# A change to a kernel

A Trainium2 kernel in raw Bass. Each change is traced through the code before it is run; then its result is given, and at the end why.

## The kernel

This version passes the check below. Parts that the changes do not touch are left out, as marked.

~~~python
from contextlib import ExitStack
import concourse.bass as bass
from concourse import mybir
ALU = mybir.AluOpType
ACT = mybir.ActivationFunctionType
F32 = mybir.dt.float32
F32R = mybir.dt.float32r
BF16 = mybir.dt.bfloat16
I32 = mybir.dt.int32
U32 = mybir.dt.uint32
U8 = mybir.dt.uint8
AX = mybir.AxisListType
P = 128
GT = 512
ET = 256
PASSES = ((0, 0), (0, 1), (1, 0))
MASKED = -1e30
class Chain:
    def __init__(self, eng, sem):
        self.eng, self.sem, self.base, self.k = eng, sem, 0, 0
    def on(self, eng):
        self.eng = eng
        return self
    def link(self, ins):
        self.k += 1
        ins.then_inc(self.sem, 1)
        self.eng.wait_ge(self.sem, self.base + self.k)
def adaln_block(nc, d, out):
    T, D = d["x"].shape
    B = d["cond"].shape[0]
    S = T // B
    C = d["cond"].shape[1]
    NT, KC, G = T // P, D // P, T // GT
    TG = GT // P
    NB = NT // B
    E1, _, M1 = d["W1"].shape
    MC = M1 // P
# ... lines 38 to 40 left out
    E2, _, H2 = d["w_gate"].shape
# ... lines 42 to 46 left out
    QT = S // P
    with ExitStack() as ctx:
        def sem(name):
            return ctx.enter_context(nc.semaphore(name))
        def sb(name, shape, dt=F32):
            return ctx.enter_context(nc.sbuf_tensor(name, shape, dt))
        psum = ctx.enter_context(nc.psum_tensor("psum", [P, 8, GT], F32))
        ps = [psum[:, i, :] for i in range(8)]
        ident = sb("ident", [P, P])
        act_hi = sb("act_hi", [P, KC, T], F32R)
        act_lo = sb("act_lo", [P, KC, T], F32R)
        actT = (act_hi, act_lo)
# ... lines 59 to 62 left out
        y_rows = nc.dram_tensor("y_rows", [LONG, D], F32, kind="Internal").ap()
        top2 = sb("top2", [P, NT, 8])
        place = sb("place", [P, NT, 2], U32)
        tiles = sb("tiles", [P, 3, E1], I32)
        dve_chain = Chain(None, sem("dve_chain"))
        turned, hi_done, lo_done = sem("tr_turned"), sem("tr_hi"), sem("tr_lo")
# ... lines 69 to 103 stand in the diff
            chain.eng.wait_ge(act_ack, n_done)
            chain.link(chain.eng.reciprocal(tmp, tmp))
        def stage_gate1():
            def sem(name):
                gate_sems.append(nc.alloc_semaphore(name=name))
                return gate_sems[-1]
            loaded, tok_in, w_in = [sem(f"g1_xT{g}") for g in range(G)], sem("g1_x"), sem("g1_w")
            idn = sem("g1_ident")
            wready, asplit = sem("g1_wready"), sem("g1_split")
            sq, logit, cbias = sem("g1_sq"), sem("g1_logit"), sem("g1_cbias")
            filled, selected, ranked, placed, scattered = (sem(f"g1_{x}") for x in (
                "filled", "selected", "ranked", "placed", "scattered"))
            root_in, root, ein, eout = sem("g1_rootin"), sem("g1_root"), sem("g1_ein"), sem("g1_eout")
            with ExitStack() as st:
                def sbl(name, shape, dt=F32):
                    return st.enter_context(nc.sbuf_tensor(name, shape, dt))
                xT = sbl("g1_xTraw", [P, KC, T])
                xk = sbl("g1_xtok", [P, NT, D])
                junk = sbl("g1_junk", [P, D])
# ... lines 123 to 127 left out
                cT, cTb = sbl("g1_cT", [C, B]), sbl("g1_cTb", [C, B, P])
                ss, r = sbl("g1_ss", [P, NT]), sbl("g1_r", [P, NT])
                bb = sbl("g1_bias", [P, B, E1])
                z, w8 = sbl("g1_z", [P, NT, E1]), sbl("g1_w8", [P, NT, E1])
                mx, sm = sbl("g1_mx", [P, NT]), sbl("g1_sm", [P, NT])
                top = top2
# ... lines 134 to 162 left out
                def _(pool):
                    pool.memset(ident[:, :], 0.0).then_inc(idn, 1)
                    pool.wait_ge(idn, 1)
                    pool.affine_select(out=ident[:, :], in_=ident[:, :], compare_op=ALU.not_equal, fill=1.0,
                                       base=0, pattern=[[-1, P]], channel_multiplier=1).then_inc(idn, 1)
# ... lines 168 to 176 left out
                    pool.affine_select(out=tri[:, :], in_=tri[:, :], compare_op=ALU.is_gt, fill=0.0,
                                       base=0, pattern=[[1, P]], channel_multiplier=-1).then_inc(idn, 1)
                    pool.affine_select(out=tri8[:, :, :], in_=tri8[:, :, :], compare_op=ALU.is_gt, fill=0.0,
                                       base=0, pattern=[[1, E1], [-1, E1]], channel_multiplier=0).then_inc(idn, 1)
# ... lines 181 to 190 left out
                def _(act):
                    act.dma_start(xk[:, :, :], x_tok).then_inc(tok_in, 16)
                    act.wait_ge(tok_in, 16)
                    for i in range(NT):
                        if i:
                            act.wait_ge(sq, i)
                        act.activation(junk[:, :], xk[:, i, :], ACT.Square,
                                       accum_out=ss[:, i:i + 1]).then_inc(sq, 1)
# ... lines 199 to 310 left out
                def sbl(name, shape, dt=F32):
                    return st.enter_context(nc.sbuf_tensor(name, shape, dt))
# ... lines 313 to 480 left out
                    def hi(n, c):
                        h = (h1, h2)[c // (CP // 2)]
                        k = 2 * (c % (CP // 2))
                        dve.wait_ge(evac, (n + 1) * CH + 2 * c + 2)
                        dve.tensor_copy(h[0][:, k:k + 2, :], u[:, c, :, :]).then_inc(h_hi, 1)
# ... lines 486 to 513 left out
        def weights_split(dve, ch, pairs, done):
            for raw, hi, lo in pairs:
                ch.link(dve.tensor_copy(hi, raw))
                dve.tensor_tensor(lo, raw, hi, ALU.subtract).then_inc(done, 1)
        def norm_root(chain, req, var_ap, tmp, eps, scale=1.0):
            chain.eng.tensor_scalar(tmp, var_ap, scale, eps, ALU.mult, ALU.add).then_inc(req, 1)
# ... lines 520 to 531 left out
                def sbl(name, shape, dt=F32):
                    return st.enter_context(nc.sbuf_tensor(name, shape, dt))
# ... lines 534 to 580 left out
                def _(sp):
                    sp.dma_start(raw[:, :, :], d["Wqkv"].rearrange("(k p) n -> p k n", p=P)).then_inc(w_in, 16)
                    sp.dma_start(bq[:, :], d["bq_cols"]).then_inc(w_in, 16)
                    sp.dma_start(bkv[:, :], d["bqkv"][D:3 * D].partition_broadcast(P)).then_inc(w_in, 16)
                    for n, name in enumerate(("g1", "be1")):
                        sp.dma_start(gb[:, n, :], d[name].partition_broadcast(P)).then_inc(gin, 16)
                    for n, name in enumerate(("Wg", "Wu")):
                        sp.dma_start(ff_raw[n][:, :, :], d[name].rearrange("(k p) n -> p k n", p=P)).then_inc(ff_in[n], 16)
# ... lines 589 to 600 left out
                    def turn(kind, g):
                        pe.wait_ge((summed, normed)[kind == "r"], g + 1)
                        for k in range(KC):
                            bank = take((kind, g * KC + k))
                            for j in range(TG):
                                last = pe.transpose(bank[:, j * P:(j + 1) * P],
                                                    y[:, g * TG + j, k * P:(k + 1) * P], ident[:, :])
                            last.then_inc(turned, 1)
# ... lines 609 to 676 left out
                    def hi(n):
                        k, sl = split_at(n)
                        act.wait_ge(turned, n0 + n + 1)
                        act.activation(act_hi[:, k, sl], turned_bank(n), ACT.Copy).then_inc(hi_done, 1)
# ... lines 681 to 744 left out
                    def lo(n):
                        k, sl = split_at(n)
                        dve.wait_ge(hi_done, n0 + n + 1)
                        dve.tensor_tensor(act_lo[:, k, sl], turned_bank(n), act_hi[:, k, sl],
                                          ALU.subtract).then_inc(lo_done, 1)
# ... lines 750 to 801 left out
                    def norm(g):
                        norm_group(ch, y, g, mv, rstd, root, g + 1)
                        gain_group(ch, y, g, gb[:, 0, :], group_rows(gb[:, 1, :])).then_inc(normed, 1)
# ... lines 805 to 843 left out
        def group_rows(row):
            return row.unsqueeze(1).to_broadcast([P, TG, D])
# ... lines 846 to 858 left out
        def stage_feed_forward(raw, raw_in):
            d_in, wsp, gin, bin_, padded = (sem(f"ff_{x}") for x in ("din", "wsplit", "gin", "bin", "padded"))
            xin, biased, xbiased = [sem(f"ff_x{g}") for g in range(G)], sem("ff_biased"), sem("ff_xbiased")
            hps, sil, h32d, hhi, hsp = (sem(f"ff_{x}") for x in ("hps", "silu", "h32", "hhi", "hsplit"))
            ops, used, rreq, root, normed = (sem(f"ff_{x}") for x in ("ops", "used", "rreq", "root", "normed"))
            n0 = turns_done[0]
            turns_done[0] += KC * G
            with ExitStack() as st:
                def sbl(name, shape, dt=F32):
                    return st.enter_context(nc.sbuf_tensor(name, shape, dt))
# ... lines 869 to 940 left out
                    def hi(g):
                        sl = slice(g * GT, (g + 1) * GT)
                        for k in range(KC):
                            act.wait_ge(turned, n0 + g * KC + k + 1)
                            act.activation(act_hi[:, k, sl], ps[6 + k % 2], ACT.Copy).then_inc(hi_done, 1)
# ... lines 946 to 965 left out
                def _(pool):
# ... lines 967 to 969 left out
                    for s in range(NS):
# ... lines 971 to 974 left out
                        if m in (1, 3):
                            sl = slice(g * TG, (g + 1) * TG)
# ... lines 977 to 983 left out
                def _(dve):
# ... lines 985 to 1005 left out
                    def lo(g):
                        sl = slice(g * GT, (g + 1) * GT)
                        for k in range(KC):
                            dve.wait_ge(hi_done, n0 + g * KC + k + 1)
                            dve.tensor_tensor(act_lo[:, k, sl], ps[6 + k % 2], act_hi[:, k, sl],
                                              ALU.subtract).then_inc(lo_done, 1)
                    def add(g):
# ... lines 1013 to 1023 left out
                        sl = slice(g * TG, (g + 1) * TG)
                        norm_root(ch, rreq, mv[:, sl, 1], rstd[:, sl], 1e-5)
                    def gain(g):
                        dve.wait_ge(xbiased, g + 1)
                        gain_group(ch, y, g, gb[:, 0, :], xk[:, g * TG:(g + 1) * TG, :]).then_inc(normed, 1)
                    for s in range(NS):
# ... lines 1030 to 1035 left out
                        if g and m == 0:
                            if g >= 2:
                                lo(g - 2)
                            add(g - 1)
                            hidden(s)
                        if g and m == 3:
                            norm_group(ch, y, g - 1, mv, rstd, root, g)
                        if g and m == 4:
                            gain(g - 1)
                    lo(G - 2)
                    add(G - 1)
# ... lines 1047 to 1053 stand in the diff
            with ExitStack() as st:
                def sbl(name, shape, dt=F32):
                    return st.enter_context(nc.sbuf_tensor(name, shape, dt))
                raw = sbl("pj_raw", [P, 3, KC, D])
                w = [sbl(f"pj_w{h}", [P, 3, KC, D], F32R) for h in "hl"]
                m32 = sbl("pj_m32", [P, QT, S // 4], I32)
                m8 = m32[:, :, :].bitcast(U8)
                free = sbl("pj_free", [P, QT, QT])
# ... lines 1062 to 1067 left out
                def _(sp):
                    for n, name in enumerate(("WqT", "WkT", "WvT")):
                        sp.dma_start(raw[:, n, :, :], d[name].rearrange("(k p) n -> p k n", p=P)).then_inc(w_in, 16)
                    sp.dma_start(m32[:, :, :], d["mask"].rearrange("(q p) t -> p q t", p=P)).then_inc(m_in, 16)
                @block.gpsimd
                def _(pool):
                    pool.memset(one[:, :], 1.0).then_inc(cset, 1)
                    pool.iota(rank[:, :], pattern=[[1, QT]], base=0, channel_multiplier=0,
                              allow_small_or_imprecise_dtypes=True).then_inc(cset, 1)
                @block.tensor
                def _(pe):
                    u = 0
                    for n in range(2):
                        pe.wait_ge(wsp, n + 1)
# ... lines 1082 to 1103 left out
                def _(act):
                    for u in range(2 * KC * G):
                        m, g = u // G % KC, u % G
                        dst = (qp, kT)[u // (KC * G)][0]
                        act.wait_ge(qps, u + 1)
                        act.activation(dst[:, m, g * GT:(g + 1) * GT], ps[u % 4][:, :], ACT.Copy).then_inc(qhi, 1)
                    for i in range(NT):
                        act.wait_ge(vps, i + 1)
                        act.activation(v_tok[:, i, :], ps[4 + i % 3][:, 0:D], ACT.Copy).then_inc(vev, 1)
                @block.vector
                def _(dve):
# ... lines 1115 to 1118 left out
                    for u in range(2 * KC * G):
                        m, g = u // G % KC, u % G
                        hi, lo = (qp, kT)[u // (KC * G)]
                        sl = slice(g * GT, (g + 1) * GT)
                        dve.wait_ge(qhi, u + 1)
                        dve.tensor_tensor(lo[:, m, sl], ps[u % 4][:, :], hi[:, m, sl], ALU.subtract).then_inc(qlo, 1)
                    dve.wait_ge(m_in, 16)
                    dve.tensor_scalar(mbias[:, :, :], m8, MASKED, None, ALU.mult).then_inc(mready, 1)
# ... lines 1127 to 1139 left out
                    ch.link(dve.tensor_copy(n_live[:, :], nl[:, :]))
                    dve.wait_ge(cset, 2)
                    ch.link(dve.tensor_scalar(rb[:, :], lv[:, :], 1000.0, -900.0, ALU.mult, ALU.add))
                    ch.link(dve.tensor_tensor(rb[:, :], rb[:, :], rank[:, :], ALU.subtract))
                    ch.link(dve.max(srt[:, :], rb[:, :]))
                    ch.link(dve.tensor_scalar(srt[:, :], srt[:, :], -1.0, 100.0, ALU.mult, ALU.add))
                    ch.link(dve.tensor_scalar(rb[:, :], srt[:, :], float(QT), None, ALU.is_lt))
# ... lines 1147 to 1153 stand in the diff
             ptps, ptev, pvps, scaled, added, fin) = (sem(f"at_{x}") for x in names)
            with ExitStack() as st:
                def sbl(name, shape, dt=F32):
                    return st.enter_context(nc.sbuf_tensor(name, shape, dt))
                hm = sbl("at_hm", [P, HC])
                ones = sbl("at_ones", [P, HC])
                assert KC * T == B * KC * HC * P
                kb = [v[:, :, :].rearrange("p k t -> p (k t)").rearrange("p (b c h t) -> p b c h t", b=B, c=KC, h=HC)
                      for v in actT]
# ... lines 1163 to 1174 left out
                HB = GT // P
                SCALE = float(HD) ** -0.5
                scr = lambda s: psum[:, 2 * (s % 2):2 * (s % 2) + 2, :].rearrange("p b (h t) -> p (b h) t", t=P)
                ptb = psum[:, 4:6, :].rearrange("p b (h t) -> p (b h) t", t=P)
                at = lambda s: (s // NSTEP, (s % NSTEP) // KC, s % KC)
                hs = lambda c: slice(c * HC, (c + 1) * HC)
                def key_tile(eng, part, b, c, jt):
                    return eng.tensor_tensor(
# ... lines 1183 to 1188 stand in the diff
                    pe.nop().then_inc(ptps, 2)
                    def scores(j, s):
                        b, u, c = at(s)
                        step = j * NS + s
                        if s % NSTEP < KC:
                            pe.wait_ge(kb_hi, (j * B + b) * KC + c + 1)
                            pe.wait_ge(kb_lo, (j * B + b) * KC + c + 1)
# ... lines 1196 to 1252 left out
                def _(pool):
# ... lines 1254 to 1268 left out
                    def scale(j, s):
# ... lines 1270 to 1303 left out
                def _(dve):
# ... lines 1305 to 1317 left out
                    with dve.Fori(0, n) as j:
# ... lines 1319 to 1323 left out
                        for s in range(NS):
# ... lines 1325 to 1338 left out
                            dve.tensor_tensor(pn[:, s % 2, 0:NP].rearrange("p (h t) -> p h t", t=P), scr(s),
                                              mn[:, s % 2, :].unsqueeze(2).to_broadcast([P, HC, P]),
                                              ALU.subtract).then_inc(sub, 1)
# ... lines 1342 to 1344 left out
                    dve.reciprocal(rc[:, :, :], acc[:, :, :, :, HD].rearrange("p b u h -> p (b u) h")).then_inc(fin, 1)
                    dve.wait_ge(fin, 1)
                    for b in range(B):
                        last = dve.tensor_tensor(rc[:, b * QT:(b + 1) * QT, :], rc[:, b * QT:(b + 1) * QT, :],
                                                 pen[:, :].unsqueeze(2).to_broadcast([P, QT, NH]), ALU.add)
                    last.then_inc(fin, 1)
                    dve.wait_ge(fin, 2)
                    for i in range(B * QT):
# ... lines 1353 to 1489 stand in the diff
                        last = dve.max(top[:, i, :], sc[:, i, :])
                    ch.link(last)
# ... lines 1492 to 1534 stand in the diff
                                     d[name].rearrange("(c p) n -> p c n", p=P)).then_inc(win[0], 16)
                    o_tok = out.rearrange("(i p) d -> p i d", p=P)
                    for g in range(G):
                        sp.wait_ge(used, (E2 * G + g + 1) * TG + 4)
                        sp.dma_start(o_tok[:, g * TG:(g + 1) * TG, :], y[:, g * TG:(g + 1) * TG, :]).then_inc(stored, 16)
                    sp.wait_ge(stored, 16 * G)
                @block.tensor
                def _(pe):
                    def up(s, step, e):
                        par, g = (s // G) % 2, s % G
                        if g == 0:
                            pe.wait_ge(wsp, e + 1)
                        for v, (o, bank) in enumerate(((0, ps[s % 2]), (OU, ps[2 + s % 2]))):
                            pe.wait_ge((sil, h32d)[v], step + 1)
# ... lines 1549 to 1552 left out
                            last.then_inc(hps, 1)
                    def down(s, step):
                        par = (s // G) % 2
                        pe.wait_ge(hsp, step + 1)
                        for j in range(TG):
                            pe.wait_ge(used, step * TG + j + 1)
# ... lines 1559 to 1583 left out
                def _(act):
                    act.nop().then_inc(sil, 2)
                    def body(s, step, *_):
                        if s is None:
                            return
                        act.wait_ge(hps, 2 * step + 1)
                        act.wait_ge(h32d, step + 1)
                        act.activation(sl_sb[:, s % 2, :], ps[s % 2][:, :], ACT.Silu).then_inc(sil, 1)
                    hidden_steps(act, body)
                @block.gpsimd
                def _(pool):
                    def body(s, step, *_):
                        if s is None:
                            return
                        pool.wait_ge(hhi, step + 1)
                        pool.tensor_tensor(hh[1][:, s % HS, :], h32[:, s % 2, :], hh[0][:, s % HS, :],
                                           ALU.subtract).then_inc(hsp, 1)
                    hidden_steps(pool, body)
                @block.vector
                def _(dve):
                    dve.nop().then_inc(h32d, 2)
                    dve.nop().then_inc(used, 4)
                    def split(par, loads, ch):
                        dve.wait_ge(win[par], 48 * loads)
# ... lines 1608 to 1615 stand in the diff
                            dve.wait_ge(hps, 2 * step + 2)
                            if out_s is not None:
                                dve.wait_ge(hsp, step - 1)
                            dve.tensor_tensor(h32[:, s % 2, :], ps[2 + s % 2][:, :], sl_sb[:, s % 2, :],
                                              ALU.mult).then_inc(h32d, 1)
                            dve.wait_ge(h32d, step + 3)
                            dve.tensor_copy(hh[0][:, s % HS, :], h32[:, s % 2, :]).then_inc(hhi, 1)
                        if out_s is not None:
                            g = out_s % G
                            first = (step - LAG) * TG
                            for j in range(TG):
                                i = g * TG + j
                                dve.wait_ge(ops, first + j + 1)
                                dve.wait_ge(used, first + 1)
                                dve.scalar_tensor_tensor(out=y[:, i, :], in0=ps[4 + j][:, 0:D],
                                                         scalar=comb[:, i, bass.ds(2 * t + out_s // G, 1)],
                                                         in1=y[:, i, :], op0=ALU.mult, op1=ALU.add).then_inc(used, 1)
                            if g == G - 1 and s is not None:
                                par = out_s // G
                                if not (last_turn and par):
                                    chains[par].base, chains[par].k = t + 1, 0
                                    split(par, t + 2, chains[par])
                    hidden_steps(dve, body)
        stage_gate1()
        stage_experts1()
        qp = [sb(f"qp{h}", [P, KC, T], F32R) for h in "hl"]
        with ExitStack() as st:
            ff_raw = [st.enter_context(nc.sbuf_tensor(f"ff_raw{n}", [P, KC, F], F32)) for n in range(2)]
            ff_in = [sem(f"ff_in{n}") for n in range(2)]
# ... lines 1645 to 1650 stand in the diff
            kT = [sbm(f"kT{h}", [P, KC, T], F32R) for h in "hl"]
# ... lines 1652 to 1665 stand in the diff
    from concourse import mybir as mb
    from concourse.bass_utils import run_bass_kernel_spmd as run
    a = {k: np.asarray(v) for k, v in inputs.items()}
    x = a["x"]
    arrays = {
        "x": x.reshape(-1, x.shape[-1]), "xT": x.reshape(-1, x.shape[-1]).T,
        "cond": a["cond_256"], "condT": a["cond_256"].T, "mask": a["mask_SxS_bk1"].view(np.int32),
# ... lines 1673 to 1700 left out
~~~

## The check

Each version is built for the chip and then run in the instruction-level simulator with its race detector on. The run must end, and the outputs must be finite and agree with the reference within bounds. A version can fail by a data race, a semaphore race, a deadlock, NaN or inf, wrong values, a read of memory that it has not written, or a refusal by the build. The simulator fills memory that was never written with NaN and refuses most reads of bytes that still belong to an earlier tile. The race detector takes semaphore waits and drains, with what follows from them, as order. Queue order serves between TensorE's matmuls and transposes, except in the row-tile case below; on another engine it does not order a compute instruction's write after an earlier compute instruction's read, whatever the distance. It also counts as data races, when nothing orders them, two engines on one PSUM bank and 32-partition quadrant, reads included; two matmuls from different row tiles of one tiling mode into one bank and quadrant; and two Pool instructions in which different Q7 cores both read or both write the same 16 partitions, the cores being counted from each operand's start partition. A wait on an engine's compute instruction covers its earlier compute instructions. Most reads of SBUF or PSUM bytes last written under another tensor's name are refused, padding included.

## Change 1, to the kernel above

~~~diff
--- before.py
+++ after.py
@@ -69,35 +69,6 @@
         turns_done = [0]
         gate_sems = []
         x_tok = d["x"].rearrange("(i p) d -> p i d", p=P)
-        def transpose_stage(src):
-            n0 = turns_done[0]
-            turns_done[0] += KC * G
-            with nc.Block() as block:
-                @block.tensor
-                def _(pe):
-                    for u in range(KC * G):
-                        k, g = u % KC, u // KC
-                        if u >= 4:
-                            pe.wait_ge(lo_done, n0 + u - 3)
-                        for j in range(TG):
-                            t = pe.transpose(ps[u % 4][:, j * P:(j + 1) * P],
-                                             src[:, g * TG + j, k * P:(k + 1) * P], ident[:, :])
-                        t.then_inc(turned, 1)
-                @block.scalar
-                def _(act):
-                    for u in range(KC * G):
-                        k, g = u % KC, u // KC
-                        act.wait_ge(turned, n0 + u + 1)
-                        act.activation(act_hi[:, k, g * GT:(g + 1) * GT], ps[u % 4][:, :],
-                                       ACT.Copy).then_inc(hi_done, 1)
-                @block.vector
-                def _(dve):
-                    for u in range(KC * G):
-                        k, g = u % KC, u // KC
-                        sl = slice(g * GT, (g + 1) * GT)
-                        dve.wait_ge(hi_done, n0 + u + 1)
-                        dve.tensor_tensor(act_lo[:, k, sl], ps[u % 4][:, :], act_hi[:, k, sl],
-                                          ALU.subtract).then_inc(lo_done, 1)
         def norm_rows(chain, act_req, act_ack, n_done, var_ap, tmp, eps, scale=1.0):
             chain.link(chain.eng.tensor_scalar(tmp, var_ap, scale, eps, ALU.mult, ALU.add))
             chain.eng.tensor_copy(tmp, tmp).then_inc(act_req, 1)
@@ -1047,7 +1018,7 @@
                     norm_group(ch, y, G - 1, mv, rstd, root, G)
                     gain(G - 1)
                     lo(G - 1)
-        def stage_project(kT, v_tok, n_live, live_at, mbias, pen, onesb, identb):
+        def stage_project(kT, v_tok, n_live, live_at, mbias, pen, identb):
             w_in, wsp = sem("pj_win"), sem("pj_wsplit")
             qps, qhi, qlo, vps, vev = (sem(f"pj_{x}") for x in ("qps", "qhi", "qlo", "vps", "vev"))
             m_in, cnt_in, cnt_ps, mready, cset = (sem(f"pj_{x}") for x in ("min", "cntin", "cntps", "mready", "cset"))
@@ -1147,7 +1118,7 @@
                     ch.link(dve.tensor_tensor(srt[:, :], srt[:, :], rb[:, :], ALU.mult))
                     ch.link(dve.tensor_copy(live_at[:, :], srt[:, :]))
                     dve.wait_ge(mready, 1)
-        def stage_attention(kT, v_tok, n_live, live_at, mbias, pen, identb):
+        def stage_attention(kT, v_tok, n_live, live_at, mbias, pen, identb, load_ahead):
             names = ("init", "kbhi", "kblo", "vb", "mb", "sps", "red", "mnew", "diff", "moved", "sub", "pex",
                      "ptps", "ptev", "pvps", "scaled", "added", "fin")
             (init, kb_hi, kb_lo, vb_set, mb_set, sps, red, mnew, diff, moved, sub, pex,
@@ -1183,6 +1154,9 @@
                         kb[part][:, b, c, :, :],
                         kT[part][:, c, bass.ds(b * S + jt * P, P)].unsqueeze(1).to_broadcast([P, HC, P]),
                         hm[:, :].unsqueeze(2).to_broadcast([P, HC, P]), ALU.mult)
+                @block.sync
+                def _(sp):
+                    load_ahead(sp)
                 @block.tensor
                 def _(pe):
                     n = nc.tensor.value_load(n_live[0:1, 0:1], min_val=1, max_val=QT)
@@ -1353,137 +1327,175 @@
                         dve.tensor_tensor(v_tok[:, i, :].rearrange("p (h e) -> p h e", e=HD),
                                           acc[:, i // QT, i % QT, :, 0:HD],
                                           rc[:, i, :].unsqueeze(2).to_broadcast([P, NH, HD]), ALU.mult)
-        def stage_condition(xc, comb, E2):
-            names = ("win", "wsp", "cin", "sil", "csb", "mod", "ops", "used", "sq", "req", "ack")
-            w_in, wsp, cin, sil, csb, modp, ops, used, sq, req, ack = (sem(f"cd_{x}") for x in names)
+        def stage_condition(xc, comb, pre, loaded, e2_raw, e2_w, e2_in, e2_split):
+            raw, wc, cT, bc, rs, gw = pre
+            names = ("sil", "csb", "mod", "wsp", "ops", "copied", "sq", "rreq", "root", "normed", "sq2",
+                     "rturned", "rhi", "rlo", "gsq", "groot", "gnormed", "gps", "gsp", "lps", "zin", "zout", "root2")
+            (sil, csb, modp, wsp, ops, copied, sq, rreq, root, normed, sq2,
+             rturned, rhi, rlo, gsq, groot, gnormed, gps, gsp, lps, zin, zout, root2) = (sem(f"cd_{x}") for x in names)
+            n0 = turns_done[0]
+            turns_done[0] += KC * G
             with ExitStack() as st:
                 def sbl(name, shape, dt=F32):
                     return st.enter_context(nc.sbuf_tensor(name, shape, dt))
-                raw = sbl("cd_raw", [P, KC, D])
                 w = [sbl(f"cd_w{h}", [P, KC, D], F32R) for h in "hl"]
-                wc, cT = sbl("cd_wc", [C, 2 * D]), sbl("cd_cT", [C, B])
-                cb = sbl("cd_cb", [C, B, P])
-                bc, rs = sbl("cd_bc", [P, 2 * D]), sbl("cd_rs", [P, D])
-                mod = sbl("cd_mod", [P, B, 2 * D])
-                ss, r = sbl("cd_ss", [P, NT]), sbl("cd_r", [P, NT])
-                junk = sbl("cd_junk", [P, D])
+                cb, mod = sbl("cd_cb", [C, B, P]), sbl("cd_mod", [P, B, 2 * D])
+                ss, r, ss2 = sbl("cd_ss", [P, NT]), sbl("cd_r", [P, NT]), sbl("cd_ss2", [P, NT])
+                junk = sbl("cd_junk", [P, 2, 2, D])
+                gj, gn = sbl("cd_gj", [E2, D]), sbl("cd_gn", [E2, 1])
+                gT = [sbl(f"cd_gT{h}", [P, KC, E2], F32R) for h in "hl"]
+                z, sc, rep = sbl("cd_z", [P, NT, E2]), sbl("cd_sc", [P, NT, E2]), sbl("cd_rep", [P, NT, E2])
+                top, sm = sbl("cd_top", [P, NT, 8]), sbl("cd_sm", [P, NT])
                 block = st.enter_context(nc.Block())
-                @block.sync
-                def _(sp):
-                    sp.dma_start(raw[:, :, :], d["WoT"].rearrange("(k p) n -> p k n", p=P)).then_inc(w_in, 16)
-                    sp.dma_start(wc[:, :], d["WcT"]).then_inc(cin, 16)
-                    sp.dma_start(cT[:, :], d["condT"]).then_inc(cin, 16)
-                    sp.dma_start(bc[:, :], d["bc"].partition_broadcast(P)).then_inc(cin, 16)
-                    sp.dma_start(rs[:, :], d["rms_scale"].partition_broadcast(P)).then_inc(cin, 16)
+                tiles_of = lambda g: range(g * TG, (g + 1) * TG)
                 @block.tensor
                 def _(pe):
+                    def turn(g, first_bank, done, free, n):
+                        for k in range(KC):
+                            if g:
+                                pe.wait_ge(free, n + (g - 1) * KC + k + 1)
+                            for j in range(TG):
+                                last = pe.transpose(ps[first_bank + k % 2][:, j * P:(j + 1) * P],
+                                                    xc[:, g * TG + j, k * P:(k + 1) * P], ident[:, :])
+                            last.then_inc(done, 1)
+                    def product(g):
+                        pe.wait_ge(lo_done, n0 + (g + 1) * KC)
+                        for i in tiles_of(g):
+                            if i >= 2:
+                                pe.wait_ge(copied, i - 1)
+                            for n, (k, (a, b)) in enumerate((k, p) for k in range(KC) for p in PASSES):
+                                last = pe.matmul(ps[2 + i % 2][:, 0:D], actT[a][:, k, i * P:(i + 1) * P],
+                                                 w[b][:, k, :], start=n == 0, stop=n == 3 * KC - 1)
+                            last.then_inc(ops, 1)
+                    def logits(g):
+                        pe.wait_ge(rlo, (g + 1) * KC)
+                        for i in tiles_of(g):
+                            for n, (k, (a, b)) in enumerate((k, p) for k in range(KC) for p in PASSES):
+                                last = pe.matmul(ps[7][:, i * E2:(i + 1) * E2], actT[a][:, k, i * P:(i + 1) * P],
+                                                 gT[b][:, k, :], start=n == 0, stop=n == 3 * KC - 1)
+                        last.then_inc(lps, 1)
+                    def turn_result(g):
+                        pe.wait_ge(normed, g + 1)
+                        turn(g, 4, rturned, rlo, 0)
+                    turn(0, 0, turned, lo_done, n0)
                     pe.wait_ge(csb, 1)
                     for b in range(B):
-                        pe.matmul(ps[4 + b][:, :], cb[:, b, :], wc[:, :], start=True, stop=True).then_inc(modp, 1)
+                        pe.matmul(ps[6 + b], cb[:, b, :], wc[:, :], start=True, stop=True).then_inc(modp, 1)
                     pe.wait_ge(wsp, 1)
-                    for i in range(NT):
-                        if i >= 4:
-                            pe.wait_ge(used, i - 3)
-                        for n, (k, (a, b)) in enumerate((k, p) for k in range(KC) for p in PASSES):
-                            last = pe.matmul(ps[i % 4][:, 0:D], actT[a][:, k, i * P:(i + 1) * P],
-                                             w[b][:, k, :], start=n == 0, stop=n == 3 * KC - 1)
-                        last.then_inc(ops, 1)
+                    for g in range(G + 1):
+                        if g + 1 < G:
+                            turn(g + 1, 0, turned, lo_done, n0)
+                        if g < G:
+                            product(g)
+                        if g == 0:
+                            pe.wait_ge(gnormed, 1)
+                            pe.wait_ge(normed, 1)
+                            for k in range(KC):
+                                last = pe.transpose(ps[6][:, k * E2:(k + 1) * E2], gw[:, k * P:(k + 1) * P],
+                                                    ident[0:E2, 0:E2])
+                            last.then_inc(gps, 1)
+                            pe.wait_ge(gsp, 1)
+                        else:
+                            turn_result(g - 1)
+                            logits(g - 1)
                 @block.scalar
                 def _(act):
-                    act.wait_ge(cin, 64)
+                    def hi(g, banks, wait, done, n):
+                        sl = slice(g * GT, (g + 1) * GT)
+                        for k in range(KC):
+                            act.wait_ge(wait, n + g * KC + k + 1)
+                            act.activation(act_hi[:, k, sl], ps[banks + k % 2], ACT.Copy).then_inc(done, 1)
+                    def squares(g, ready, per, sums, done):
+                        for i in tiles_of(g):
+                            act.wait_ge(ready, i + 1 if per else g + 1)
+                            if i >= 2:
+                                act.wait_ge(done, i - 1)
+                            act.activation(junk[:, per, i % 2, :], xc[:, i, :], ACT.Square,
+                                           accum_out=sums[:, i:i + 1]).then_inc(done, 1)
+                    act.wait_ge(loaded, 16 * 6)
                     act.activation(cT[:, :], cT[:, :], ACT.Silu).then_inc(sil, 1)
-                    for i in range(NT):
-                        act.wait_ge(used, i + 1)
-                        if i:
-                            act.wait_ge(sq, i)
-                        act.activation(junk[:, :], xc[:, i, :], ACT.Square, accum_out=ss[:, i:i + 1]).then_inc(sq, 1)
-                    act.wait_ge(req, 1)
-                    act.activation(r[:, :], r[:, :], ACT.Sqrt).then_inc(ack, 1)
-                @block.vector
-                def _(dve):
-                    ch = dve_chain.on(dve)
-                    dve.wait_ge(sil, 1)
-                    dve.tensor_copy(cb[:, :, :], cT[:, :].unsqueeze(2).to_broadcast([C, B, P])).then_inc(csb, 1)
-                    dve.wait_ge(w_in, 16)
-                    weights_split(dve, ch, [(raw[:, :, :], w[0][:, :, :], w[1][:, :, :])], wsp)
-                    for b in range(B):
-                        dve.wait_ge(modp, b + 1)
-                        ch.link(dve.tensor_tensor(mod[:, b, :], ps[4 + b][:, :], bc[:, :], ALU.add))
-                        ch.link(dve.scalar_tensor_tensor(out=mod[:, b, D:2 * D], in0=mod[:, b, D:2 * D], scalar=1.0,
-                                                         in1=rs[:, :], op0=ALU.add, op1=ALU.mult))
-                    for i in range(NT):
-                        dve.wait_ge(ops, i + 1)
-                        dve.tensor_copy(xc[:, i, :], ps[i % 4][:, 0:D]).then_inc(used, 1)
-                    dve.wait_ge(used, NT)
-                    dve.wait_ge(sq, NT)
-                    norm_rows(ch, req, ack, 1, ss[:, :], r[:, :], 1e-6, 1.0 / D)
-                    for i in range(NT):
-                        last = dve.tensor_scalar(xc[:, i, :], xc[:, i, :], r[:, i:i + 1], None, ALU.mult)
-                    ch.link(last)
-                    for b in range(B):
-                        v = xc[:, b * NB:(b + 1) * NB, :]
-                        ch.link(dve.tensor_tensor(v, v, mod[:, b, D:2 * D].unsqueeze(1).to_broadcast([P, NB, D]), ALU.mult))
-                        ch.link(dve.tensor_tensor(v, v, mod[:, b, 0:D].unsqueeze(1).to_broadcast([P, NB, D]), ALU.add))
-        def stage_gate2(xc, comb):
-            names = ("gin", "sq", "gate_rows", "gps", "gsp", "lps", "ein", "eout", "isq", "iroot")
-            gin, sq, r1, gps, gsp, lps, ein, eout, isq, iroot = (sem(f"g2_{x}") for x in names)
-            with ExitStack() as st:
-                def sbl(name, shape, dt=F32):
-                    return st.enter_context(nc.sbuf_tensor(name, shape, dt))
-                gw, gj = sbl("g2_gw", [E2, D]), sbl("g2_gj", [E2, D])
-                gn = sbl("g2_gn", [E2, 1])
-                gT = [sbl(f"g2_gT{h}", [P, KC, E2], F32R) for h in "hl"]
-                ss, junk = sbl("g2_ss", [P, NT]), sbl("g2_junk", [P, D])
-                z, sc, rep = sbl("g2_z", [P, NT, E2]), sbl("g2_sc", [P, NT, E2]), sbl("g2_rep", [P, NT, E2])
-                top, sm = sbl("g2_top", [P, NT, 8]), sbl("g2_sm", [P, NT])
-                block = st.enter_context(nc.Block())
-                @block.sync
-                def _(sp):
-                    sp.dma_start(gw[:, :], d["gate_w"]).then_inc(gin, 16)
-                @block.scalar
-                def _(act):
-                    act.wait_ge(gin, 16)
-                    act.activation(gj[:, :], gw[:, :], ACT.Square, accum_out=gn[:, :]).then_inc(isq, 1)
-                    for i in range(NT):
-                        if i:
-                            act.wait_ge(sq, i)
-                        act.activation(junk[:, :], xc[:, i, :], ACT.Square, accum_out=ss[:, i:i + 1]).then_inc(sq, 1)
-                    act.wait_ge(isq, 1)
-                    act.activation(gn[:, :], gn[:, :], ACT.Sqrt).then_inc(iroot, 1)
-                    act.wait_ge(sq, NT)
-                    act.activation(ss[:, :], ss[:, :], ACT.Sqrt).then_inc(iroot, 1)
-                    act.wait_ge(ein, 1)
-                    act.activation(z[:, :, :], z[:, :, :], ACT.Exp, scale=-1.0).then_inc(eout, 1)
-                @block.tensor
-                def _(pe):
-                    pe.wait_ge(r1, 1)
-                    for k in range(KC):
-                        last = pe.transpose(ps[0][:, k * E2:(k + 1) * E2], gw[:, k * P:(k + 1) * P], ident[0:E2, 0:E2])
-                    last.then_inc(gps, 1)
-                    pe.wait_ge(gsp, 1)
-                    for i in range(NT):
-                        for n, (k, (a, b)) in enumerate((k, p) for k in range(KC) for p in PASSES):
-                            last = pe.matmul(ps[1][:, i * E2:(i + 1) * E2], actT[a][:, k, i * P:(i + 1) * P],
-                                             gT[b][:, k, :], start=n == 0, stop=n == 3 * KC - 1)
-                    last.then_inc(lps, 1)
+                    act.activation(gj[:, :], gw[:, :], ACT.Square, accum_out=gn[:, :]).then_inc(gsq, 1)
+                    hi(0, 0, turned, hi_done, n0)
+                    act.wait_ge(gsq, 1)
+                    act.activation(gn[:, :], gn[:, :], ACT.Sqrt).then_inc(groot, 1)
+                    for g in range(G + 1):
+                        if g + 1 < G:
+                            hi(g + 1, 0, turned, hi_done, n0)
+                        if g < G:
+                            squares(g, copied, 1, ss, sq)
+                            act.wait_ge(rreq, g + 1)
+                            sl = slice(g * TG, (g + 1) * TG)
+                            act.activation(r[:, sl], r[:, sl], ACT.Sqrt).then_inc(root, 1)
+                        if g:
+                            hi(g - 1, 4, rturned, rhi, 0)
+                            squares(g - 1, normed, 0, ss2, sq2)
+                    act.wait_ge(sq2, NT)
+                    act.activation(ss2[:, :], ss2[:, :], ACT.Sqrt).then_inc(root2, 1)
+                    act.wait_ge(zin, 1)
+                    act.activation(z[:, :, :], z[:, :, :], ACT.Exp, scale=-1.0).then_inc(zout, 1)
                 @block.vector
                 def _(dve):
                     ch = dve_chain.on(dve)
                     bc3 = lambda v: v.unsqueeze(2).to_broadcast([P, NT, E2])
-                    dve.wait_ge(iroot, 2)
+                    def lo(g, banks, wait, done, n):
+                        sl = slice(g * GT, (g + 1) * GT)
+                        for k in range(KC):
+                            dve.wait_ge(wait, n + g * KC + k + 1)
+                            dve.tensor_tensor(act_lo[:, k, sl], ps[banks + k % 2], act_hi[:, k, sl],
+                                              ALU.subtract).then_inc(done, 1)
+                    def norm(g):
+                        sl, b = slice(g * TG, (g + 1) * TG), g * TG // NB
+                        dve.wait_ge(root, g + 1)
+                        ch.link(dve.reciprocal(r[:, sl], r[:, sl]))
+                        for i in tiles_of(g):
+                            last = dve.scalar_tensor_tensor(out=xc[:, i, :], in0=xc[:, i, :], scalar=r[:, i:i + 1],
+                                                            in1=mod[:, b, D:2 * D], op0=ALU.mult, op1=ALU.mult)
+                        ch.link(last)
+                        dve.tensor_tensor(xc[:, sl, :], xc[:, sl, :], group_rows(mod[:, b, 0:D]), ALU.add).then_inc(normed, 1)
+                    dve.wait_ge(loaded, 16 * 6)
+                    dve.wait_ge(sil, 1)
+                    dve.tensor_copy(cb[:, :, :], cT[:, :].unsqueeze(2).to_broadcast([C, B, P])).then_inc(csb, 1)
+                    weights_split(dve, ch, [(raw[:, :, :], w[0][:, :, :], w[1][:, :, :])], wsp)
+                    lo(0, 0, hi_done, lo_done, n0)
+                    for b in range(B):
+                        dve.wait_ge(modp, b + 1)
+                        ch.link(dve.tensor_tensor(mod[:, b, :], ps[6 + b], bc[:, :], ALU.add))
+                        ch.link(dve.scalar_tensor_tensor(out=mod[:, b, D:2 * D], in0=mod[:, b, D:2 * D], scalar=1.0,
+                                                         in1=rs[:, :], op0=ALU.add, op1=ALU.mult))
+                    dve.wait_ge(groot, 1)
                     ch.link(dve.tensor_scalar(gn[:, :], gn[:, :], 1e-12, None, ALU.max))
                     ch.link(dve.reciprocal(gn[:, :], gn[:, :]))
-                    dve.tensor_scalar(gw[:, :], gw[:, :], gn[:, 0:1], None, ALU.mult).then_inc(r1, 1)
-                    dve.wait_ge(gps, 1)
-                    gsrc = ps[0][:, 0:KC * E2].rearrange("p (k e) -> p k e", k=KC)
-                    ch.link(dve.tensor_copy(gT[0][:, :, :], gsrc))
-                    dve.tensor_tensor(gT[1][:, :, :], gsrc, gT[0][:, :, :], ALU.subtract).then_inc(gsp, 1)
-                    ch.link(dve.tensor_scalar(ss[:, :], ss[:, :], 1e-12, None, ALU.max))
-                    ch.link(dve.reciprocal(ss[:, :], ss[:, :]))
-                    dve.wait_ge(lps, 1)
-                    dve.tensor_tensor(z[:, :, :], ps[1][:, 0:NT * E2].rearrange("p (i e) -> p i e", i=NT),
-                                      bc3(ss[:, :]), ALU.mult).then_inc(ein, 1)
-                    dve.wait_ge(eout, 1)
+                    dve.tensor_scalar(gw[:, :], gw[:, :], gn[:, 0:1], None, ALU.mult).then_inc(gnormed, 1)
+                    for g in range(G + 1):
+                        if g + 1 < G:
+                            lo(g + 1, 0, hi_done, lo_done, n0)
+                        if g < G:
+                            for i in tiles_of(g):
+                                dve.wait_ge(ops, i + 1)
+                                dve.tensor_copy(xc[:, i, :], ps[2 + i % 2][:, 0:D]).then_inc(copied, 1)
+                            dve.wait_ge(sq, (g + 1) * TG)
+                            norm_root(ch, rreq, ss[:, g * TG:(g + 1) * TG], r[:, g * TG:(g + 1) * TG], 1e-6, 1.0 / D)
+                        if g in (1, 2):
+                            dve.wait_ge(e2_in[g - 1], 48)
+                            ch.link(dve.tensor_copy(e2_w[g - 1][0][:, :], e2_raw[:, g - 1, :]))
+                            dve.tensor_tensor(e2_w[g - 1][1][:, :], e2_raw[:, g - 1, :], e2_w[g - 1][0][:, :],
+                                              ALU.subtract).then_inc(e2_split, 1)
+                        if g:
+                            lo(g - 1, 4, rhi, rlo, 0)
+                        if g < G:
+                            norm(g)
+                        if g == 0:
+                            dve.wait_ge(gps, 1)
+                            gsrc = ps[6][:, 0:KC * E2].rearrange("p (k e) -> p k e", k=KC)
+                            ch.link(dve.tensor_copy(gT[0][:, :, :], gsrc))
+                            dve.tensor_tensor(gT[1][:, :, :], gsrc, gT[0][:, :, :], ALU.subtract).then_inc(gsp, 1)
+                    dve.wait_ge(root2, 1)
+                    ch.link(dve.tensor_scalar(ss2[:, :], ss2[:, :], 1e-12, None, ALU.max))
+                    ch.link(dve.reciprocal(ss2[:, :], ss2[:, :]))
+                    dve.wait_ge(lps, G)
+                    dve.tensor_tensor(z[:, :, :], ps[7][:, 0:NT * E2].rearrange("p (i e) -> p i e", i=NT),
+                                      bc3(ss2[:, :]), ALU.mult).then_inc(zin, 1)
+                    dve.wait_ge(zout, 1)
                     ch.link(dve.tensor_scalar(z[:, :, :], z[:, :, :], 1.0, None, ALU.add))
                     ch.link(dve.reciprocal(sc[:, :, :], z[:, :, :]))
                     for i in range(NT):
@@ -1492,43 +1504,38 @@
                     for i in range(NT):
                         last = dve.match_replace(out=rep[:, i, :], in_to_replace=top[:, i, :],
                                                  in_values=sc[:, i, :], imm_value=-1.0)
+                    ch.link(last)
                     ch.link(dve.tensor_reduce(sm[:, :], top[:, :, :], AX.X, ALU.add))
                     ch.link(dve.reciprocal(sm[:, :], sm[:, :]))
                     ch.link(dve.tensor_scalar(rep[:, :, :], rep[:, :, :], 0.0, None, ALU.is_lt))
                     ch.link(dve.tensor_tensor(sc[:, :, :], sc[:, :, :], rep[:, :, :], ALU.mult))
                     dve.memset(comb[:, :, E2:E2 + 1], 1.0)
                     ch.link(dve.tensor_tensor(comb[:, :, 0:E2], sc[:, :, :], bc3(sm[:, :]), ALU.mult))
-        def stage_experts2(comb):
-            names = ("wsp", "dve", "hps", "sil", "h32", "hhi", "hsp", "ops", "used", "out")
-            win = [sem(f"e2_win{n}") for n in range(2)]
-            wsp, dch, hps, sil, h32d, hhi, hsp, ops, used, stored = (sem(f"e2_{x}") for x in names)
+        OU, OD, NW2 = KC * H2, 2 * KC * H2, 2 * KC * H2 + D
+        def load_expert2(sp, raw, win, e, slot):
+            for name, o, c, n in (("w_gate", 0, KC, H2), ("w_up", OU, KC, H2), ("w_down", OD, 1, D)):
+                src = d[name].rearrange("e (c p) n -> p e c n", p=P)[:, bass.ds(e, 1), :, :]
+                sp.dma_start(raw[:, slot, o:o + c * n].rearrange("p (a c n) -> p a c n", a=1, c=c),
+                             src).then_inc(win[slot], 16)
+        def stage_experts2(comb, raw, w, win, wsp):
+            names = ("dve", "hps", "sil", "h32", "hhi", "hsp", "ops", "used", "out")
+            dch, hps, sil, h32d, hhi, hsp, ops, used, stored = (sem(f"e2_{x}") for x in names)
             LAG = 2
             NE = E2 + 1
-            NW = 2 * KC * H2 + D
-            OU, OD = KC * H2, 2 * KC * H2
             SP_ = 2 * G
             HS = 4
             with ExitStack() as st:
                 def sbl(name, shape, dt=F32):
                     return st.enter_context(nc.sbuf_tensor(name, shape, dt))
-                raw = sbl("e2_raw", [P, 2, NW])
-                w = [[sbl(f"e2_w{p}{h}", [P, NW], F32R) for h in "hl"] for p in range(2)]
                 sl_sb, h32 = sbl("e2_silusb", [P, 2, GT]), sbl("e2_h32sb", [P, 2, GT])
                 hh = [sbl(f"e2_h{h}", [P, HS, GT], F32R) for h in "hl"]
                 block = st.enter_context(nc.Block())
                 @block.sync
                 def _(sp):
-                    def load(e, slot):
-                        for name, o, c, n in (("w_gate", 0, KC, H2), ("w_up", OU, KC, H2), ("w_down", OD, 1, D)):
-                            src = d[name].rearrange("e (c p) n -> p e c n", p=P)[:, bass.ds(e, 1), :, :]
-                            sp.dma_start(raw[:, slot, o:o + c * n].rearrange("p (a c n) -> p a c n", a=1, c=c),
-                                         src).then_inc(win[slot], 16)
-                    load(0, 0)
-                    load(1, 1)
                     with sp.Fori(1, E2 // 2) as t:
                         for slot in range(2):
                             sp.wait_ge(wsp, 2 * t - 1 + slot)
-                            load(2 * t + slot, slot)
+                            load_expert2(sp, raw, win, 2 * t + slot, slot)
                     sp.wait_ge(wsp, E2 - 1)
                     for name, o, c, n in (("sw_gate", 0, KC, H2), ("sw_up", OU, KC, H2), ("sw_down", OD, 1, D)):
                         sp.dma_start(raw[:, 0, o:o + c * n].rearrange("p (c n) -> p c n", c=c),
@@ -1608,8 +1615,6 @@
                         ch.link(dve.tensor_copy(w[par][0][:, :], raw[:, par, :]))
                         dve.tensor_tensor(w[par][1][:, :], raw[:, par, :], w[par][0][:, :], ALU.subtract).then_inc(wsp, 1)
                     chains = [Chain(dve, dch), Chain(dve, sem("e2_dve2"))]
-                    for par in range(2):
-                        split(par, 1, chains[par])
                     def body(s, step, out_s, t, last_turn):
                         if s is not None:
                             dve.wait_ge(sil, step + 3)
@@ -1645,6 +1650,20 @@
             stage_linear_attention(qp, ff_raw, ff_in)
             stage_feed_forward(ff_raw, ff_in)
         v_tok = sb("v_tok", [P, NT, D])
+        pre = (sb("cd_raw", [P, KC, D]), sb("cd_wc", [C, 2 * D]), sb("cd_cT", [C, B]), sb("cd_bc", [P, 2 * D]),
+               sb("cd_rs", [P, D]), sb("cd_gw", [E2, D]))
+        e2_raw = sb("e2_raw", [P, 2, NW2])
+        pre_in, e2_in, e2_split = sem("cd_loaded"), [sem(f"e2_in{n}") for n in range(2)], sem("e2_split")
+        def load_ahead(sp):
+            raw, wc, cT, bc, rs, gw = pre
+            sp.dma_start(cT[:, :], d["condT"]).then_inc(pre_in, 16)
+            sp.dma_start(gw[:, :], d["gate_w"]).then_inc(pre_in, 16)
+            sp.dma_start(raw[:, :, :], d["WoT"].rearrange("(k p) n -> p k n", p=P)).then_inc(pre_in, 16)
+            sp.dma_start(wc[:, :], d["WcT"]).then_inc(pre_in, 16)
+            sp.dma_start(bc[:, :], d["bc"].partition_broadcast(P)).then_inc(pre_in, 16)
+            sp.dma_start(rs[:, :], d["rms_scale"].partition_broadcast(P)).then_inc(pre_in, 16)
+            for slot in range(2):
+                load_expert2(sp, e2_raw, e2_in, slot, slot)
         with ExitStack() as st:
             def sbm(name, shape, dt=F32):
                 return st.enter_context(nc.sbuf_tensor(name, shape, dt))
@@ -1652,14 +1671,12 @@
             mbias = sbm("mbias", [P, QT, S], BF16)
             n_live, live_at = sbm("n_live", [P, 1], I32), sbm("live_at", [P, 8], I32)
             pen, identb = sbm("pen", [P, QT]), sbm("identb", [P, P], BF16)
-            stage_project(kT, v_tok, n_live, live_at, mbias, pen, None, identb)
-            stage_attention(kT, v_tok, n_live, live_at, mbias, pen, identb)
-        transpose_stage(v_tok)
+            stage_project(kT, v_tok, n_live, live_at, mbias, pen, identb)
+            stage_attention(kT, v_tok, n_live, live_at, mbias, pen, identb, load_ahead)
         comb = sb("comb", [P, NT, E2 + 1])
-        stage_condition(v_tok, comb, E2)
-        transpose_stage(v_tok)
-        stage_gate2(v_tok, comb)
-        stage_experts2(comb)
+        e2_w = [[sb(f"e2_w{p}{h}", [P, NW2], F32R) for h in "hl"] for p in range(2)]
+        stage_condition(v_tok, comb, pre, pre_in, e2_raw, e2_w, e2_in, e2_split)
+        stage_experts2(comb, e2_raw, e2_w, e2_in, e2_split)
 def kernel(**inputs):
     import numpy as np
     import concourse.bacc as bacc
~~~

### Trace

1. Hunks in order.
   - `transpose_stage` is removed (banks 0-3; `turned`, `hi_done`, `lo_done`).
   - `stage_project` loses the `onesb` parameter.
   - `stage_attention` gains `load_ahead`, run on a new sync body.
   - `stage_condition` and `stage_gate2` are merged into one group-pipelined stage on banks 0-7, with new semaphores, `junk` slots, `gT`, `z` and `ss2`. It also splits the first two experts' weights into `e2_w`, incrementing `e2_split`.
   - A link is added after `match_replace`.
   - `load_expert2` is hoisted. `stage_experts2` takes `raw, w, win, wsp` from outside, and its first loads are dropped.
   - The two initial `split(par, 1, chains[par])` calls in `stage_experts2` are removed.
   - Buffers `pre`, `e2_raw`, `e2_w` and `load_ahead` are added at the outer level, and the calls are rewired.

2. Sizes. `ps[6 + b]` takes a product of width 2D in one 512-column bank, so D=256 and KC=2; TG=4. B is at most 2, from `ps[6 + b]`. G is not printed; G=4 is taken for the hand run (NT=16, NB=8).

3. Do the preloads land before their readers? `load_ahead` issues six DMAs on `pre_in`, 96 in all. ACT and DVE both wait `loaded, 16 * 6`, the full count, which the Trainium skill's DMA page requires before data may be taken as landed. PE reads `cb` and `wc` after `csb`, incremented by DVE after that wait. `gw` is squared by ACT, then rewritten by DVE after `groot`, which follows `gsq` on ACT. Each `e2_in[slot]` receives three increments of 16, and the split waits 48. The names match the tensors written. Closed.

4. Banks 0-1, trips g=0, 1, 3. `turn(0)` needs no free wait. `turn(1)` for k=0 and 1 waits `lo_done` n0+1 and n0+2, which `lo(0)` on DVE supplies after ACT's `hi_done`. `turn(3)` waits n0+5 and n0+6, from `lo(2)`. ACT's read precedes DVE's, and both precede the next PE write. No two engines meet in one bank.

5. Banks 2-3. Tile i waits `copied, i - 1` for i>=2: tile 2 waits 1, the copy of tile 0 from bank 2; tile 15 waits 14, the copy of tile 13 from bank 3. Closed.

6. Banks 4-7. `turn_result(1)` waits `rlo` 1 and 2, set by `lo(0, 4, ...)`. Bank 6 is read for `mod` and rewritten only after `gnormed` and `normed`, which come later on DVE than the linked adds. Bank 7 gets logits after `rlo`; DVE reads them only after `lps` reaches G. Each logit group finishes before the next `start=True` clears the bits of that bank, which the Trainium skill's PSUM page says leaves data alone.

7. Could `act_hi` be overwritten while `product(g)` reads it? The second `hi(g, 4, ...)` waits `rturned`, after `normed` g+1, after `copied`, after `ops`. That chain orders it. `xc`: the copy of tile i follows `ops`, covering PE's transposes of it; the scaling waits `root`, which follows ACT's squares. `junk` slot i%2 is rewritten after `done >= i-1`, when tile i-2 is finished. Closed.

8. Does the merged stage stall?
   - g=0: PE runs turn 1, product 0, then waits `gnormed` and `normed`. DVE runs lo 1, copies, `sq` 4, `rreq`, `norm(0)`, then waits `gps`; PE gives it and DVE returns `gsp`.
   - g=1: ACT does hi 2, squares 1 and `root` 2, then the result's hi 0. DVE sends `rreq` 2 before waiting `rhi`, so both proceed.
   - g=4: PE does turn_result 3 and logits 3; ACT ends with `sq2` 16; DVE's `lo(3, 4, ...)` gives the last `rlo`.

   No cycle here.

9. The expert stage's counts. `win`: 48 are already present per slot, and the next wait is `48 * loads` with loads `t + 2`, so 96 at t=0. `wsp` (`e2_split`) is 2 on entry, satisfying SP's t=1 waits of 1 and 2. Those two counts survive the move.

10. What else did the removed calls leave behind? Each did `ch.link(dve.tensor_copy(w[par][0]...))` on `chains[par]`, raising that chain's own semaphore, `dch` or `e2_dve2`, to 1. In the new version the same copies are linked through `dve_chain` inside `stage_condition`. So `dch` and `e2_dve2` enter the loop at 0.

11. Is that first 1 needed? The body executes `chains[par].base, chains[par].k = t + 1, 0`, then `split(par, t + 2, chains[par])`. The link sets k=1, increments the semaphore and waits for `base + k` = t+2. The first turn has t=0: `comb` is indexed `2 * t + out_s // G`, and `48 * (t + 2)` must mean the second load. Before the change the semaphore went 1 to 2 and the wait for 2 passed. Now it goes 0 to 1 and the wait asks for 2.

12. Could something else raise it? `dch` is made from the name `e2_dve` in `stage_experts2`, and the printed DVE preamble gives nops only to `h32d` and `used`. `e2_dve2` is anonymous within `chains`, so nothing but its chain can raise it. Lines 1559-1583 are left out, but the diff changes none of them, and in the old code any extra increment is unneeded, since 1 plus 1 meets 2 exactly.

13. When is it reached? At the first `out_s` with g == G-1 and par 0 in turn t=0, with `s` not None; `last_turn` does not apply to par 0. DVE increments to 1 and waits for 2. No later increment of that semaphore can come, since only DVE links it and DVE is stopped. PE then waits on `wsp` and `used`, SP on `wsp` and `used`, ACT on `hps`.

14. Weighing. The new stage's buffers, banks and waits close as traced. The total of SBUF cannot be formed from the printed lines; the growth is about 11 KiB if the down projection's single chunk means H2=128. The certain fault on every schedule is the chain base still assuming the removed first link: DVE should stop in the expert stage's first reload, a hang.

Verdict before the run: it deadlocks (chance of passing: 3 in 100).

### Result

The version deadlocked.

~~~text
DeadlockException: Deadlock detected!
simulate(): machine quiescent with 13 timeline(s) still parked — deadlock:
  Core 0: DVE waits for an instruction of its own.
  The program has branches, so an instruction said to be still to come may never run.
  Core 0: DVE is stuck at I-10515 (TensorTensor, kernel.py:1616): e2_dve (Sem233) is 1 and must be >= 2. DVE I-10513 (TensorCopy, kernel.py:1615) adds 1 on each pass of its loop, and DVE is stuck in that loop at I-10515; 1 more instruction would add to it.
  Core 0: SP is stuck at I-11176 (FusedRegOps, just before kernel.py:1518): e2_split (Sem179) is 2 and must be >= 3. DVE I-10515 (TensorTensor, kernel.py:1616) would add 1, but DVE is stuck at it; 2 more instructions would add to it.
  Core 0: PL is stuck at I-10212 (TensorTensor, kernel.py:1606): e2_hhi (Sem237) is 6 and must be >= 7. DVE I-10283 (TensorCopy, kernel.py:1627) adds 1 on each pass of its loop, and DVE is stuck in that loop at I-10515; 17 more instructions woul
~~~

## Trying a fix

Step 11 found this fault: `e2_dve` is 1 and must be >= 2, at I-10515 behind the copy I-10513. The SP and PL lines follow from DVE's stop; the PL line is cut. The shared `base` assignment needs `t`, which also mends `e2_dve2`.

~~~diff
--- before.py
+++ after.py
@@ -1639,5 +1639,5 @@
                                 par = out_s // G
                                 if not (last_turn and par):
-                                    chains[par].base, chains[par].k = t + 1, 0
+                                    chains[par].base, chains[par].k = t, 0
                                     split(par, t + 2, chains[par])
                     hidden_steps(dve, body)
~~~

In turn t each chain has been raised t times, so the link raises it to t + 1 and now waits for t + 1. Both parities use the line, and `48 * loads` and `e2_split` keep their right counts. The copy is still waited for before its result is subtracted. The remaining risk is a second fault in the merged stage or late in the expert loop, which the stop may have hidden; its printed waits close, so a pass is likely. Chance of passing: 88 in 100.

The patched version passed the check.

The run confirms that `t` is the base both chains need and that no further fault stopped the check; the patched version was not run on a chip. The patch cures the fault and gives up nothing: the wait still holds each subtraction behind its copy, and the early split in `stage_condition` stays. Raising each chain's semaphore once before the loop would also do.

## Why change 1 failed

The deciding rule, that a wait must match increments that really come, follows from the code and the message. Before the change, `for par in range(2): split(par, 1, chains[par])` ran ahead of the loop and supplied the 1 that the later base counted on. The Trainium skill's page on debugging hangs lists unsatisfiable semaphore waits as a cause, so a chip would be expected to hang too (not run).

The trace in hindsight. The trace's forecast of a deadlock was right, by the right cause; steps 10 and 11 decided it.

One false detail. Step 13 says "SP on `wsp` and `used`"; SP is stuck only at `e2_split`. That is `sp.wait_ge(wsp, 2 * t - 1 + slot)` with t = 2, slot 0, and the `used` waits come later in its program. The printed message ends before PE and ACT, so it does not settle what that step says of them; PE too can stand at only one of the two waits named.

Step 12 leaned on left-out lines, but the value after DVE's own link shows that nothing else had raised the semaphore by then. G = 4 was an assumption. The 11 KiB of step 14 does not recount for the attention stage: with D = 256, KC = 2 and H2 = 128, the new `pre` and `e2_raw` take about 8 + 6 = 14 KiB per partition there. The patched version keeps all else in the change and passed, so the parts that steps 3 to 9 cover hold no fault that the check sees.

To carry over. When a change moves or deletes the first use of a counted chain, recount every later absolute base on that chain's own semaphore; counts kept on other semaphores, such as `wsp` and `win` here, do not show the loss.
